# A change to a kernel

A Trainium2 kernel in raw Bass. Each change is traced through the code before it is run; then its result is given, and at the end why.

## The inputs

From the reference program:

~~~python
kernel_name = 'mk_flamingo_gated_d2_seqx_r8_71bb53'
~~~

The reference program's inputs, by name, type and shape:

~~~text
x: float32 [16, 64, 512]
ctx_1024: float32 [16, 64, 128]
_lenS2: int32 [16]
mask_SxS2_ff0: float32 [64, 64]
g_xattn: float32 [2]
g_ffn: float32 [2]
L0_xattn_L_sy: float32 [64, 64]
L0_xattn_L_gy_w: float32 [64, 128]
L0_xattn_L_gy_b: float32 [64]
L0_xattn_L_yy_w: float32 [512, 64]
L0_xattn_L_yy_b: float32 [512]
L0_xattn_L_ys: float32 [256, 512]
L0_xattn_L_ss: float32 [256, 64]
L0_xattn_L_gs_w: float32 [256, 128]
L0_xattn_L_gs_b: float32 [256]
L0_xattn_Wa_s: float32 [64, 64]
L0_xattn_Wa_h: float32 [64, 128]
L0_xattn_ba: float32 [64]
L0_xattn_conv_w: float32 [10, 1, 101]
L0_xattn_Wa_f: float32 [64, 10]
L0_xattn_va: float32 [64]
L0_ffn_gate_w: float32 [16, 512]
L0_ffn_bias: float32 [16]
L0_ffn_Wg: float32 [16, 256, 512]
L0_ffn_Wu: float32 [16, 256, 512]
L0_ffn_Wd: float32 [16, 512, 256]
L0_ffn_Sg: float32 [256, 512]
L0_ffn_Su: float32 [256, 512]
L0_ffn_Sd: float32 [512, 256]
L1_ffn_gate_w: float32 [16, 512]
L1_ffn_w_gate_up: float32 [16, 256, 512]
L1_ffn_w_down: float32 [16, 512, 128]
L1_ffn_shared_w_gate_up: float32 [1024, 512]
L1_ffn_shared_w_down: float32 [512, 512]
~~~

## The kernel

This version passes the check below. Parts that the changes do not touch are left out, as marked.

~~~python
from contextlib import ExitStack
import numpy as np
import concourse.bass as bass
from concourse import mybir
ALU = mybir.AluOpType
# ... lines 6 to 11 stand in the diff
P = 128
B, L, H = 16, 64, 512
T, D, HS = 64, 128, 64
A, FCH, KW = 64, 10, 101
NTOK = B * L
NT = NTOK // P
HC = H // P
PAD = 13
KWP = KW + 2 * PAD
NU = T // 2
# ... lines 22 to 38 stand in the diff
NEG = -1e30
def constants():
    p = np.arange(P)
    cols = {
        "ident": np.eye(P),
        "dmask": (p[:, None] // B == np.arange(8)[None, :]),
        "bsel": (p[:, None] % B == np.arange(B)[None, :]),
        "bdmask": (p[:, None] // T == np.arange(B)[None, :] // 8),
        "tcount": np.broadcast_to(np.arange(T)[None, :], (P, T)),
        "half": np.full((P, 2 * NT), -0.5),
# ... lines 49 to 63 left out
def build(nc, a, out, stage):
    _, where = constants()
    with ExitStack() as ctx:
        def sb(name, shape, dt=F32):
            return ctx.enter_context(nc.sbuf_tensor(name, shape, dt))
# ... lines 69 to 72 left out
        bank = [ps(f"bank{i}") for i in range(8)]
        const = sb("const", [P, sum(n for _, n in where.values())])
        def cn(name, rows=P):
            at, n = where[name]
            return const[0:rows, at:at + n]
        ident = cn("ident")
        xres = sb("xres", [P, NT, H])
        hid = sb("hid", [P, NT, H])
        hidT = sb("hidT", [P, HC, NTOK])
# ... lines 82 to 90 left out
        maskb = sb("maskb", [B, T])
        lys = sb("lys", [P, HC, 4 * HS])
        lss = sb("lss", [HS, 4 * HS])
        lgs = sb("lgs", [D, 4 * HS])
        gsb = sb("gsb", [HS, 4])
        wasT = sb("wasT", [HS, 2, A])
        wahT = sb("wahT", [D, A])
        bacol = sb("bacol", [P, 1])
        convp = sb("convp", [FCH, KWP])
        wafT = sb("wafT", [FCH, A])
        va2 = sb("va2", [P, 2])
        lgyT = sb("lgyT", [D, HS])
        lsyT = sb("lsyT", [HS, HS])
# ... lines 104 to 126 stand in the diff
        pact = sb("pact", [P, NU * B])
        th = sb("th", [P, NU * B])
# ... lines 129 to 138 stand in the diff
        lb = sb("lb", [HS, B])
        tc = sb("tc", [HS, B])
# ... lines 141 to 148 stand in the diff
        ga = [sb(f"ga{i}", [P, 256]) for i in range(2)]
# ... lines 150 to 157 stand in the diff
        sc2 = sb("sc2", [P, NT, E])
        smax = sb("smax", [P, NT])
        top8 = sb("top8", [P, NT, 8])
        idx8 = sb("idx8", [P, NT, 8], U32)
        idxf = sb("idxf", [P, NT * KM])
        onehot = sb("onehot", [P, NT * KM, E])
        ohs = sb("ohs", [P, NT * KM, E])
# ... lines 165 to 191 left out
        hd = [nc.dram_tensor(f"hid_d{m}", [NTOK, H], F32).ap() for m in range(2)]
        yd = [nc.dram_tensor(f"y_d{m}", [mo.NB * P, H], F32).ap() for m, mo in enumerate(MOES)]
        amask = sb("amask", [P, T])
        ctxD = sb("ctxD", [P, B, D])
        qb = [sb(f"qb{i}", [P, R * L]) for i in range(2)]
        kb = [sb(f"kb{i}", [P, G, T]) for i in range(2)]
        vb = [sb(f"vb{i}", [P, P]) for i in range(2)]
        sm = [sb(f"sm{i}", [P, G, T]) for i in range(2)]
        amax = [sb(f"amax{i}", [P, G]) for i in range(2)]
        ap_ = [encloc, pact]
# ... lines 202 to 217 stand in the diff
                  (lys[:, :, :], a["lysT"]), (lss[:, :], a["lssT"]), (lgs[:, :], a["lgsT"]), (gsb[:, :], a["gsb"]),
                  (wasT[:, 0, :], a["wasT"]), (wasT[:, 1, :], a["wasT"]), (wahT[:, :], a["wahT"]), (bacol[0:A, :], a["ba"]),
                  (bacol[A:P, :], a["ba"]), (wafT[:, :], a["wafT"]),
                  (lgyT[:, :], a["lgyT"]), (lsyT[:, :], a["lsyT"]), (gyb[:, :], a["gyb"]), (yyT[:, :], a["yyT"]),
                  (gates_g[:, :], a["gg"]), (gw[:, :, :, :], a["gw"]), (bias0[:, :], a["bias0"]),
                  (amask[0:T, :], a["amask"]), (amask[T:P, :], a["amask"]),
                  (ctxD[0:T, :, :], a["ctxD"]), (ctxD[T:P, :, :], a["ctxD"])]
        NW = len(WLOADS) + 3
        @block.sync
        def _(sp):
            for i in range(NT):
                sp.dma_start(xres[:, i, :], a["x"][i * P:(i + 1) * P, :]).then_inc(s["x_in"], 16)
            for dst, src in WLOADS:
                sp.dma_start(dst, src).then_inc(s["w_in"], 16)
            sp.wait_ge(s["init_rdy"], 1)
            sp.dma_start(convp[:, PAD:PAD + KW], a["convw"]).then_inc(s["w_in"], 16)
            sp.dma_start(va2[0:A, 1:2], a["va"]).then_inc(s["w_in"], 16)
            sp.dma_start(va2[A:P, 0:1], a["va"]).then_inc(s["w_in"], 16)
            sp.wait_ge(s["comb_rdy"], 1)
            sp.dma_start(comb_d[0:KWP, :], comb[0:KWP, :]).then_inc(s["comb_st"], 16)
            sp.wait_ge(s["comb_st"], 16)
            windows = bass.AP(comb_d.tensor, 0, [[A, T], [1, T * A]])
            for half in range(2):
                sp.dma_start(tr_f[half * T:(half + 1) * T, :], windows).then_inc(s["toep_in"], 16)
            def mixture(m):
                mo = MOES[m]
# ... lines 244 to 252 stand in the diff
                    sp.wait_ge(s["hid_rdy"], (2 * m + 1) * NT + i + 1)
                    sp.dma_start(hd[m][i * P:(i + 1) * P, :], hid[:, i, :]).then_inc(q("hid_st"), 16)
                sp.wait_ge(q("eb_rdy"), 1)
                sp.wait_ge(q("sh_o"), NT * mo.shared)
# ... lines 257 to 278 stand in the diff
                sp.wait_ge(s["f1_yg_used"], MOES[1].K * (i + 1))
                sp.dma_start(out[i * P:(i + 1) * P, :], xres[:, i, :]).then_inc(s["out_done"], 16)
            sp.wait_ge(s["out_done"], 16 * NT)
        @block.vector
        def _(v):
            ch = [0]
            def link(ins):
                ch[0] += 1
                ins.then_inc(s["dchain"], 1)
                v.wait_ge(s["dchain"], ch[0])
            v.memset(convp[:, :], 0.0)
# ... lines 290 to 297 stand in the diff
            v.memset(alr[:, :], 0.0).then_inc(s["alT_rdy"], 1)
            v.memset(alr2[:, :], 0.0).then_inc(s["s_rdy"], 1)
            def layernorm_stats():
                for i in range(NT):
                    ins = v.bn_stats(stats[:, i, :], xres[:, i, :])
                link(ins)
# ... lines 304 to 306 left out
                v.tensor_scalar(vareps[:, :], mv[:, :, 1], EPS, None, ALU.add).then_inc(s["stat_rdy"], 1)
            def layernorm_apply(n):
                v.wait_ge(s["rstd_rdy"], n)
                if n >= 3:
                    v.wait_ge(s["f0_hid_st"], 16 * NT)
                for i in range(NT):
                    src, dst = xres[:, i, :], hid[:, i, :]
                    if n == 3:
                        src = src.rearrange("p (g r d) -> p g r d", g=G, r=R)
                        dst = dst.rearrange("p (r g d) -> p g r d", g=G, r=R)
                    v.tensor_scalar(dst, src, mv[:, i, 0:1], rstd[:, i:i + 1], ALU.subtract,
                                    ALU.mult).then_inc(s["hid_rdy"], 1)
            def transposed(n):
                for i in range(NT):
                    v.wait_ge(s["tr_rdy"], (n - 1) * NT + i + 1)
                    src = bank[i % 2][:, :].rearrange("p (c t) -> p c t", c=HC)
                    if n == 3:
                        dst = hidT[:, :, :].rearrange("p c t -> p (c t)").rearrange(
# ... lines 325 to 327 left out
                        ins.then_inc(s["tr_used"], 1)
                    else:
                        v.tensor_copy(hidT[:, :, i * P:(i + 1) * P], src).then_inc(s["tr_used"], 1)
            v.wait_ge(s["x_in"], 16 * NT)
# ... lines 332 to 334 left out
            v.wait_ge(s["w_in"], 16 * NW)
# ... lines 336 to 339 left out
            for g in (0, 1, 3):
                v.tensor_scalar(lss[:, g * HS:(g + 1) * HS], lss[:, g * HS:(g + 1) * HS], 0.5, None, ALU.mult)
            link(v.memset(nmax[:, :], 0.0))
            v.tensor_scalar(maskb[:, :], cn("tcount", B), lens_f[:, 0:1], NEG, ALU.is_ge, ALU.mult).then_inc(s["w_ready"], 1)
            for n in range(8):
                g, hf = n // 2, n % 2
                v.wait_ge(s["pre_mm"], n + 1)
                v.tensor_scalar(pre[:, hf * 32:(hf + 1) * 32, g, :],
                                bank[n % 2][0:HS, :].rearrange("p (l b) -> p l b", b=B), gsb[:, g:g + 1],
                                2.0 if g == 2 else 1.0, ALU.add, ALU.mult).then_inc(s["pre_used"], 1)
# ... lines 350 to 357 stand in the diff
            v.tensor_tensor(ctx3[:, 2, :], ctxr[:, :], ctx3[:, 1, :], ALU.subtract).then_inc(s["ctx_rest"], 1)
            v.wait_ge(s["toep_hi"], 1)
            v.tensor_tensor(tr_f[T:P, :], tr_f[T:P, :], toepA[T:P, :], ALU.subtract).then_inc(s["toep_rest"], 1)
# ... lines 361 to 381 stand in the diff
                                cn("dmask").unsqueeze(1).unsqueeze(3).broadcast_to([P, 4, 8, 2]),
                                ALU.mult).then_inc(s["x_rdy"], 1)
                v.wait_ge(s["eb_rdy"], l + 1)
# ... lines 385 to 403 stand in the diff
                clink(v.scalar_tensor_tensor(lb[:, :], tg[:, 1, :], 1.0, c2[:, :], ALU.add, ALU.mult))
                v.scalar_tensor_tensor(c2[:, :], lb[:, :], 0.5, la[:, :], ALU.mult, ALU.add).then_inc(s["c2_rdy"], 1)
                v.wait_ge(s["tc_rdy"], l + 1)
                v.wait_ge(s["shist_rdy"], l + 1)
                v.scalar_tensor_tensor(s2[:, :], tg[:, 3, :], 1.0, tc[:, :], ALU.add, ALU.mult).then_inc(s["s_rdy"], 1)
                assert k[0] == PER
            ch[0] += L * PER
            for i in range(NT):
                v.wait_ge(s["y_mm"], i + 1)
                ins = v.scalar_tensor_tensor(xres[:, i, :], bank[i % 2][:, :], gates_g[:, 0:1], xres[:, i, :], ALU.mult,
                                             ALU.add)
                ins.then_inc(s["x1_rdy"], 1)
            v.wait_ge(s["x1_rdy"], NT)
            link(v.tensor_scalar(halfg[:, :], gates_g[:, :], 0.5, None, ALU.mult))
            def route(m):
                mo = MOES[m]
                K, NB, NK = mo.K, mo.NB, NT * mo.K
                q = lambda n: s[f"{mo.tag}_{n}"]
                g_ffn = gates_g[:, 2 + m:3 + m]
                if m == 0:
                    v.wait_ge(q("act_done"), 1)
# ... lines 425 to 427 left out
                else:
                    v.wait_ge(q("logit_mm"), 1)
# ... lines 430 to 472 left out
                v.tensor_scalar(ebi[:, 0:NB], ebf[:, 0:NB], float(E - 1), None, ALU.min).then_inc(q("eb_rdy"), 1)
# ... lines 474 to 498 left out
            def shared(m):
# ... lines 500 to 507 left out
                    v.tensor_tensor(zb[p_][:, :], ga[p_][:, :], hb[:, 256:512], ALU.mult).then_inc(q("sh_z"), 1)
                def outer(n):
                    p_ = n % 2
                    v.wait_ge(q("sh_zt"), n + 1)
                    v.tensor_copy(zT[p_][:, :, :], bank[2][:, 0:256].rearrange("p (c t) -> p c t", c=2)).then_inc(q("sh_ztr"), 1)
                    v.wait_ge(q("sh_o"), n + 1)
                    i = n % NT
                    if n >= NT:
                        v.wait_ge(q("sh_x"), n - NT + 1)
                    v.scalar_tensor_tensor(xres[:, i, :], bank[3 + p_][:, :], halfg[:, 2 + m:3 + m], xres[:, i, :],
                                           ALU.mult, ALU.add).then_inc(q("sh_x"), 1)
# ... lines 519 to 523 left out
            def experts(m):
                mo = MOES[m]
                I, IC = mo.I, mo.IC
                q = lambda n: s[f"{mo.tag}_{n}"]
                base = ch[0]
                def inner(b):
                    v.wait_ge(q("th_rdy"), b.n + 1)
                    v.scalar_tensor_tensor(ga[b.par][:, 0:I], gth[b.par][:, 0:I], 1.0, bank[2 + b.par][:, 0:I], ALU.add,
                                           ALU.mult).then_inc(s["dchain"], 1)
                    v.wait_ge(s["dchain"], base + 1 + b.n)
                    v.tensor_tensor(zb[b.par][:, 0:I], ga[b.par][:, 0:I], bank[2 + b.par][:, I:2 * I], ALU.mult).then_inc(q("z_rdy"), 1)
                def outer(b):
                    v.wait_ge(q("zt_mm"), b.n + 1)
                    v.tensor_copy(zT[b.par][:, 0:IC, :], bank[4][:, 0:I].rearrange("p (c t) -> p c t", c=IC)).then_inc(q("zt_rdy"), 1)
                def step(b, first=False):
                    if not first:
# ... lines 540 to 548 stand in the diff
                ch[0] += mo.NB
            def combine(m):
                mo = MOES[m]
                q = lambda n: s[f"{mo.tag}_{n}"]
                v.wait_ge(q("sh_x"), NT * mo.shared)
                for n in range(NT * mo.K):
                    i, k = n // mo.K, n % mo.K
                    v.wait_ge(q(f"yg_in{n % NYG}"), 16 * (n // NYG + 1))
                    if k > 0:
                        v.wait_ge(q("yg_used"), n)
                    ins = v.scalar_tensor_tensor(xres[:, i, :], yrow[n % NYG][:, :], wk[:, i, k:k + 1], xres[:, i, :],
                                                 ALU.mult, ALU.add)
                    ins.then_inc(q("yg_used"), 1)
                v.wait_ge(q("yg_used"), NT * mo.K)
            def attention():
                base = ch[0]
                def scores(n, par):
                    v.wait_ge(s["as_mm"], n + 1)
                    v.wait_ge(s["aexp_rdy"], n + 1)
                    sb_ = bank[par][:, :].rearrange("p (g t) -> p g t", g=G)
                    v.tensor_tensor(sm[par][:, :, :], sb_, amask[:, :].unsqueeze(1).broadcast_to([P, G, T]),
                                    ALU.add).then_inc(s["smx_rdy"], 1)
                    v.wait_ge(s["smx_rdy"], n + 1)
                    v.tensor_reduce(amax[par][:, :], sm[par][:, :, :], AX.X, ALU.max).then_inc(s["dchain"], 1)
                    v.wait_ge(s["dchain"], base + 1 + n)
                    v.tensor_tensor(sm[par][:, :, :], sm[par][:, :, :], amax[par][:, :].unsqueeze(2).broadcast_to([P, G, T]),
                                    ALU.subtract).then_inc(s["am_rdy"], 1)
                def norm(n, par, b, rp):
                    v.wait_ge(s["ao_mm"], n + 5)
                    v.reciprocal(arec[par][:, :], bank[4 + par][:, P:2 * P]).then_inc(s["ao_used"], 1)
                    v.wait_ge(s["ao_used"], 2 * n + 5)
                    dst = attT[:, :, :].rearrange("p r (l b) -> p b r l", b=B)[:, bass.ds(b, 1), 2 * rp:2 * rp + 2, :]
                    v.tensor_tensor(dst, bank[4 + par][:, 0:P].rearrange("p (x r l) -> p x r l", x=1, r=2),
                                    arec[par][:, :].rearrange("p (x r l) -> p x r l", x=1, r=2), ALU.mult).then_inc(s["ao_used"], 1)
                def step(n, q_, b, first=False, last=False):
                    if not last:
                        scores(n, q_ % 2)
                    if not first:
                        norm(n - 2, q_ % 2, b - 1, q_ % 2)
                N = 2 * B
                v.sem_inc(s["ao_used"], 4)
# ... lines 590 to 624 left out
        def _(g):
            def rstds(n):
                g.wait_ge(s["stat_rdy"], n)
                g.tensor_tensor(rstd[:, :], vareps[:, :], cn("half")[:, 0:NT], ALU.pow).then_inc(s["rstd_rdy"], 1)
# ... lines 629 to 641 left out
            def gathers(m):
# ... lines 643 to 646 left out
                for b in range(mo.NB):
                    g.wait_ge(q("xt_mm"), b + 1)
                    g.indirect_dma_start(out=xg[b % 2][:, :], out_offset=None, in_=hd[m],
                                         in_offset=bass.IndirectOffsetOnAxis(ap=tli[:, b:b + 1], axis=0)).then_inc(q(f"xg_in{b % 2}"), 16)
                for par in range(2):
                    g.wait_ge(q(f"ob_st{par}"), 16 * (mo.NB // 2 + 2 - par))
                for n in range(NT * mo.K):
                    if n >= NYG:
                        g.wait_ge(q("yg_used"), n - NYG + 1)
                    g.indirect_dma_start(out=yrow[n % NYG][:, :], out_offset=None, in_=yd[m],
                                         in_offset=bass.IndirectOffsetOnAxis(ap=sloti[:, n:n + 1], axis=0)).then_inc(q(f"yg_in{n % NYG}"), 16)
            def attention_operands():
                g.wait_ge(s["tr_used"], 3 * NT)
                qT = hidT[:, :, :].rearrange("p c t -> p (c t)").rearrange("p (b x) -> p b x", b=B)
                def batch(b, par):
                    g.wait_ge(s["ao_mm"], 2 * b + 2)
# ... lines 663 to 665 left out
                    g.tensor_tensor(vb[par][:, :], ctxD[:, bass.ds(b, 1), :].rearrange("p x y -> p (x y)"), cn("vmask"),
                                    ALU.mult).then_inc(s["qkv_rdy"], 1)
# ... lines 668 to 672 left out
            rstds(3)
            attention_operands()
            rstds(4)
            gathers(1)
        @block.scalar
        def _(c):
# ... lines 679 to 691 stand in the diff
                for n in range(4):
# ... lines 693 to 699 stand in the diff
                             scale=0.5).then_inc(s["tg_rdy"], 1)
                c.wait_ge(s["c2_rdy"], l + 1)
                c.activation(tc[:, :], c2[:, :], ACT.Tanh, scale=0.5).then_inc(s["tc_rdy"], 1)
            for n in range(2):
                c.wait_ge(s["yg_mm"], n + 1)
                c.activation(yg[0:HS, n * 512:(n + 1) * 512], bank[2 + n][0:HS, :], ACT.Tanh,
                             bias=gyb[:, 0:1]).then_inc(s["yg_rdy"], 1)
            def mixture(m):
                mo = MOES[m]
                I = mo.I
                q = lambda n: s[f"{mo.tag}_{n}"]
                lg = bank[6][:, 0:NT * E].rearrange("p (i e) -> p i e", e=E)
                if m == 0:
                    c.wait_ge(q("logit_mm"), 1)
                    c.activation(sc[:, :, :], lg, ACT.Tanh, scale=0.5).then_inc(q("act_done"), 1)
                else:
                    c.wait_ge(q("exp_in"), 1)
                    c.activation(sc[:, :, :], sc2[:, :, :], ACT.Exp).then_inc(q("act_done"), 1)
                for n in range(NT * mo.shared):
                    c.wait_ge(q("sh_mm"), n + 1)
                    if n >= 2:
                        c.wait_ge(q("sh_z"), n - 1)
                    c.activation(gth[n % 2][:, :], bank[n % 2][:, 0:256], ACT.Tanh, scale=0.5).then_inc(q("sh_th"), 1)
                def turned(b):
                    c.wait_ge(q("xt_mm"), b.n + 3)
                    c.copy(xgT[b.par][:, :, :], bank[b.par][:, :].rearrange("p (c t) -> p c t", c=HC)).then_inc(q("xt_rdy"), 1)
                def inner(b):
# ... lines 727 to 733 stand in the diff
                    if not last:
                        turned(b.next())
                    if not first:
                        out_(b.next(-1))
                    inner(b)
                for par in range(2):
                    c.sem_inc(q(f"ob_st{par}"), 16)
# ... lines 741 to 749 stand in the diff
            def attention():
                def probs(n, par):
                    c.wait_ge(s["am_rdy"], n + 1)
                    c.activation(ap_[par][:, :], sm[par][:, :, :].rearrange("p g t -> p (g t)"), ACT.Exp).then_inc(s["aexp_rdy"], 1)
                def turned(n, par):
                    c.wait_ge(s["at_mm"], n + 1)
                    c.copy(aT[par][:, :, :], bank[2 + par][:, :].rearrange("p (c t) -> p c t", c=4)).then_inc(s["aT_rdy"], 1)
                def step(n, q_, first=False, last=False):
                    if not last:
                        probs(n, q_ % 2)
                    if not first:
                        turned(n - 1, (q_ + 1) % 2)
                N = 2 * B
                c.sem_inc(s["aexp_rdy"], 2)
# ... lines 764 to 774 left out
        def _(t):
            def turn_hidden(n):
                for i in range(NT):
                    t.wait_ge(s["hid_rdy"], (n - 1) * NT + i + 1)
                    if i >= 2:
                        t.wait_ge(s["tr_used"], (n - 1) * NT + i - 1)
                    for c in range(HC):
                        ins = t.transpose(bank[i % 2][:, c * P:(c + 1) * P], hid[:, i, c * P:(c + 1) * P], ident)
                    ins.then_inc(s["tr_rdy"], 1)
            t.wait_ge(s["w_in"], 16 * NW)
            turn_hidden(1)
            t.wait_ge(s["w_ready"], 1)
            t.wait_ge(s["tr_used"], NT)
            for n in range(8):
                gi, hf = n // 2, n % 2
                if n >= 2:
                    t.wait_ge(s["pre_used"], n - 1)
                for c in range(HC):
                    ins = t.matmul(bank[n % 2][0:HS, :], lys[:, c, gi * HS:(gi + 1) * HS],
                                   hidT[:, c, hf * 512:(hf + 1) * 512], start=(c == 0), stop=(c == HC - 1))
                ins.then_inc(s["pre_mm"], 1)
            for t2 in range(2):
                ins = t.matmul(bank[2][t2 * A:(t2 + 1) * A, :], wahT[:, :], ctxT[:, 1 - t2:T:2, :], start=True, stop=True)
            ins.then_inc(s["enc_mm"], 1)
            t.matmul(bank[3][0:KWP, 0:A], convp[:, :], wafT[:, :], start=True, stop=True).then_inc(s["toep_mm"], 1)
# ... lines 800 to 846 stand in the diff
                t.matmul(bank[2 + n][0:HS, :], lgyT[:, :], ghist[:, n * 32:(n + 1) * 32, :], start=True, stop=False)
                t.matmul(bank[2 + n][0:HS, :], lsyT[:, :], shist[:, n * 32:(n + 1) * 32, :], start=False,
                         stop=True).then_inc(s["yg_mm"], 1)
            for i in range(NT):
                t.wait_ge(s["yg_rdy"], i // 4 + 1)
                if i >= 2:
                    t.wait_ge(s["x1_rdy"], i - 1)
                t.matmul(bank[i % 2][:, :], yg[:, i * P:(i + 1) * P], yyT[:, :], start=True, stop=True).then_inc(s["y_mm"], 1)
            def mixture(m):
                mo = MOES[m]
                I, IC, K, NB = mo.I, mo.IC, mo.K, mo.NB
                q = lambda n: s[f"{mo.tag}_{n}"]
                t.wait_ge(s["tr_used"], (2 * m + 2) * NT)
# ... lines 860 to 863 left out
                ins.then_inc(q("logit_mm"), 1)
                def sh_in(n):
                    h, i, p_ = n // NT, n % NT, n % 2
                    t.wait_ge(q("sw_in"), 32 * mo.shared)
                    if n >= 2:
                        t.wait_ge(q("sh_z"), n - 1)
# ... lines 870 to 872 left out
                    ins.then_inc(q("sh_mm"), 1)
                def sh_turn(n):
                    t.wait_ge(q("sh_z"), n + 1)
# ... lines 876 to 879 left out
                    ins.then_inc(q("sh_zt"), 1)
                def sh_out(n):
                    t.wait_ge(q("sh_ztr"), n + 1)
                    if n >= 2:
                        t.wait_ge(q("sh_x"), n - 1)
# ... lines 885 to 887 left out
                    ins.then_inc(q("sh_o"), 1)
                t.wait_ge(q("route_oh"), 1)
                rhs = msum[:, :, :].rearrange("p i e -> p (i e)")
                t.matmul(bank[7][:, 0:NT * E], cn("before"), rhs, start=True, stop=True)
                t.matmul(bank[7][:, NT * E:2 * NT * E], cn("ones"), rhs, start=True, stop=True).then_inc(q("pos_mm"), 1)
                for n in range(NT * K):
                    t.wait_ge(q("hot_rdy"), n + 1)
                    t.matmul(bank[6][:, 0:2 * NB], lowhot[n % 4][:, :], highhot[n % 4][:, :, 0:NB], start=(n == 0),
                             stop=(n == NT * K - 1)).then_inc(q("hot_mm"), 1)
# ... lines 897 to 901 left out
                        sh_in(n)
                    if n >= 1:
                        sh_out(n - 1)
                def turn(b):
                    t.wait_ge(q(f"xg_in{b.par}"), 16 * (b.h + 1))
                    for c in range(HC):
# ... lines 908 to 917 stand in the diff
                    t.wait_ge(q("z_rdy"), b.n + 1)
                    for c in range(IC):
                        ins = t.transpose(bank[4][:, c * P:(c + 1) * P], zb[b.par][:, c * P:(c + 1) * P], ident)
                    ins.then_inc(q("zt_mm"), 1)
                def outer(b):
# ... lines 923 to 929 stand in the diff
                        turn(b.next())
                    if not first:
                        zturn(b.next(-1))
                    inner(b)
# ... lines 934 to 945 stand in the diff
                outer(Turn(0, NB - 1))
            def attention():
                def scores(n, par, bpar, b, rp):
                    t.wait_ge(s["qkv_rdy"], b + 1)
                    t.matmul(bank[par][:, :], qb[bpar][:, rp * P:(rp + 1) * P], kb[bpar][:, :, :], start=True,
                             stop=True).then_inc(s["as_mm"], 1)
                def turn(n, par):
                    t.wait_ge(s["aexp_rdy"], n + 3)
                    for c in range(4):
                        ins = t.transpose(bank[2 + par][:, c * P:(c + 1) * P], ap_[par][:, c * P:(c + 1) * P], ident)
                    ins.then_inc(s["at_mm"], 1)
                def values(n, par, bpar):
                    t.wait_ge(s["aT_rdy"], n + 1)
                    t.wait_ge(s["ao_used"], 2 * n + 2)
# ... lines 960 to 965 left out
                    ins.then_inc(s["ao_mm"], 1)
                def step(n, q_, b, bq, scr=True, trn=True, val=True):
                    if scr:
                        scores(n, q_ % 2, bq % 2, b, q_ % 2)
                    if trn:
                        turn(n - 1, (q_ + 1) % 2)
                    if val:
                        values(n - 2, q_ % 2, (bq + 1) % 2)
                N = 2 * B
                t.sem_inc(s["ao_mm"], 4)
# ... lines 976 to 996 left out
def up_layout(w):
    n, rows, _ = w.shape
    return w.reshape(n, rows, HC, P).transpose(0, 3, 2, 1)
def down_layout(w):
    n, _, inner = w.shape
# ... lines 1002 to 1049 left out
~~~

## The check

Each version is built for the chip and then run in the instruction-level simulator with its race detector on. The run must end, and the outputs must be finite and agree with the reference within bounds. A version can fail by a data race, a semaphore race, a deadlock, NaN or inf, wrong values, a read of memory that it has not written, or a refusal by the build. The simulator fills memory that was never written with NaN and refuses most reads of bytes that still belong to an earlier tile. The race detector takes semaphore waits and drains, with what follows from them, as order. Queue order serves between TensorE's matmuls and transposes, except in the row-tile case below; on another engine it does not order a compute instruction's write after an earlier compute instruction's read, whatever the distance. It also counts as data races, when nothing orders them, two engines on one PSUM bank and 32-partition quadrant, reads included; two matmuls from different row tiles of one tiling mode into one bank and quadrant; and two Pool instructions in which different Q7 cores both read or both write the same 16 partitions, the cores being counted from each operand's start partition. A wait on an engine's compute instruction covers its earlier compute instructions. Most reads of SBUF or PSUM bytes last written under another tensor's name are refused, padding included.

## Change 1, to the kernel above

~~~diff
--- before.py
+++ after.py
@@ -6,6 +6,7 @@
 ACT = mybir.ActivationFunctionType
 AX = mybir.AxisListType
 F32 = mybir.dt.float32
+F16 = mybir.dt.float16
 BF16 = mybir.dt.bfloat16
 I32 = mybir.dt.int32
 U32 = mybir.dt.uint32
@@ -22,17 +23,20 @@
 E = 16
 G, R, HD = 8, 4, 16
 EPS = 1e-5
+PSCALE = 1024.0
 class Moe:
     def __init__(self, tag, inter, top, shared):
         self.tag, self.I, self.K, self.shared = tag, inter, top, shared
         self.IC = inter // P
         self.NB = NTOK * top // P + E - 1
-        assert self.NB % 2 == 1
+        assert self.NB % 4 == 3
 class Turn:
     def __init__(self, j, c):
-        self.j, self.c, self.par = j, c, c % 2
-        self.n = 2 * j + c
-        self.h = j + c // 2
+        self.j, self.c = j, c
+        self.par, self.slot = c % 2, c % 4
+        self.n = 4 * j + c
+        self.h = 2 * j + c // 2
+        self.q = j + c // 4
     def next(self, d=1):
         return Turn(self.j, self.c + d)
 MOES = [Moe("f0", 256, 4, 1), Moe("f1", 128, 2, 2)]
@@ -104,23 +108,22 @@
         gyb = sb("gyb", [HS, 1])
         yyT = sb("yyT", [HS + 1, H])
         comb = sb("comb", [P, A])
-        tr_f = sb("tr_f", [P, T * A])
-        toep_w = sb("toep_w", [P, T * A])
+        region = sb("region", [P, 3 * 4096])
+        tr_f = region[:, 4096:8192]
+        toep_w = region[:, 0:4096]
         toepA = toep_w[:, 0:2048].bitcast(BF16)
         toepB = toep_w[:, 2048:4096].bitcast(BF16)
         ctx3 = sb("ctx3", [P, 3, 8 * D], BF16)
         ctxr = sb("ctxr", [P, 8 * D])
         comb_d = nc.dram_tensor("comb_d", [P + T, A], F32).ap()
         enc = sb("enc", [P, NU * B])
-        pre_yrow = sb("pre_yrow", [P, L * 4 * B])
-        pre = pre_yrow[0:HS, :].rearrange("p (l g b) -> p l g b", l=L, g=4)
+        pre = region[0:HS, 8192:12288].rearrange("p (l g b) -> p l g b", l=L, g=4)
         ghist = sb("ghist", [D, L, B])
         shist = sb("shist", [HS, L + 1, B])
         prebuf = sb("prebuf", [HS, 4, B])
         s2 = sb("s2", [HS, B])
         c2 = sb("c2", [HS, B])
-        al3 = sb("al3", [P, 3, B], BF16)
-        al2 = sb("al2", [P, B], BF16)
+        al2 = sb("al2", [P, 2, B], F16)
         alr = sb("alr", [P, B])
         alr2 = sb("alr2", [P, B])
         encloc = sb("encloc", [P, NU * B])
@@ -129,10 +132,10 @@
         xexp = sb("xexp", [P, 4, 8, 2])
         nmax = sb("nmax", [B, 1])
         psum_e = sb("psum_e", [B, 1])
-        prob = sb("prob", [B, 2 * T])
+        prob = sb("prob", [B, T])
         rinv = sb("rinv", [B, 1])
         pn = sb("pn", [P, 2 * T])
-        ae = sb("ae", [P, 3, B], BF16)
+        ae = sb("ae", [P, 2, B], F16)
         gT = sb("gT", [D, B])
         tg = sb("tg", [HS, 4, B])
         la = sb("la", [HS, B])
@@ -141,8 +144,8 @@
         yg = sb("yg", [HS + 1, NTOK])
         gw = sb("gw", [P, 2, HC, E])
         bias0 = sb("bias0", [P, E])
-        wbuf1 = [toep_w[:, i * 2048:(i + 1) * 2048].rearrange("p (c n) -> p c n", c=HC) for i in range(2)]
-        wbuf2 = [pre_yrow[:, 2048 + i * 1024:2048 + (i + 1) * 1024].rearrange("p (c n) -> p c n", c=2) for i in range(2)]
+        wbuf1 = [region[:, i * 3072:i * 3072 + 2048].rearrange("p (c n) -> p c n", c=HC) for i in range(4)]
+        wbuf2 = [region[:, i * 3072 + 2048:(i + 1) * 3072].rearrange("p (c n) -> p c n", c=2) for i in range(4)]
         xg = [sb(f"xg{i}", [P, H]) for i in range(2)]
         xgT = [sb(f"xgT{i}", [P, HC, P]) for i in range(2)]
         gth = [sb(f"gth{i}", [P, 256]) for i in range(2)]
@@ -150,8 +153,8 @@
         zb = [sb(f"zb{i}", [P, 256]) for i in range(2)]
         zT = [sb(f"zT{i}", [P, 2, P]) for i in range(2)]
         ob = [sb(f"ob{i}", [P, H]) for i in range(2)]
-        NYG = 4
-        yrow = [pre_yrow[:, i * H:(i + 1) * H] for i in range(NYG)]
+        NYG = 8
+        yrow = [hidT[:, i // 2, (i % 2) * H:(i % 2 + 1) * H] for i in range(NYG)]
         NBM = MOES[0].NB
         KM = MOES[0].K
         sc = sb("sc", [P, NT, E])
@@ -202,16 +205,17 @@
         aT = [x[:, :].rearrange("p (c t) -> p c t", c=4) for x in (enc, th)]
         arec = [sb(f"arec{i}", [P, P]) for i in range(2)]
         attT = tr_f[:, :].rearrange("p (r t) -> p r t", r=R)
+        LOC2 = [bank[0], bank[7]]
         LOC, SW, E8, EB, AT, GT, RG = bank[0], bank[1], bank[2], bank[3], bank[4], bank[5], bank[6]
-        names = """x_in w_in dchain achain pchain rstd_rdy hid_rdy tr_rdy tr_used pre_mm pre_used toep_mm comb_rdy comb_st toep_in toep_hi toep_rest ctx_hi ctx_rest alparts_rdy
+        names = """x_in w_in dchain achain  rstd_rdy hid_rdy tr_rdy tr_used pre_mm pre_used toep_mm comb_rdy comb_st toep_in toep_hi toep_rest ctx_hi ctx_rest
         enc_mm enc_used w_ready init_rdy loc_rdy sw_rdy pact_rdy th_rdy e8_rdy x_rdy eb_rdy nmax_rdy p_rdy r_rdy at_rdy ae_rdy
         alT_rdy gt_rdy gT_rdy rg_rdy tg_rdy c2_rdy tc_rdy s_rdy prebuf_rdy ghist_rdy shist_rdy pb_free
-        yg_mm yg_rdy y_mm x1_rdy out_done stat_rdy halfg_rdy
-        qkv_rdy as_mm as_used smx_rdy am_rdy aexp_rdy at_mm aT_rdy ao_mm ao_used attb_mm att_x""".split()
+        yg_mm yg_rdy y_mm x1_rdy out_done stat_rdy
+        qkv_rdy as_mm  smx_rdy am_rdy aexp_rdy at_mm aT_rdy ao_mm ao_used attb_mm att_x""".split()
         for mo in MOES:
-            names += [f"{mo.tag}_{n}" for n in """hid_st logit_mm logit_act act_done exp_in route_oh pos_mm lists_rdy hot_rdy hot_mm hot_used
-            list_rdy eb_rdy w_in0 w_in1 xg_in0 xg_in1 xt_mm xt_rdy h_mm th_rdy a_used z_rdy zt_mm zt_rdy o_mm ob_rdy ob_st0 ob_st1
-            sw_in sh_mm sh_th sh_z sh_zt sh_ztr sh_o sh_x yg_in0 yg_in1 yg_in2 yg_in3 yg_used""".split()]
+            names += [f"{mo.tag}_{n}" for n in """hid_st logit_mm  act_done exp_in route_oh pos_mm  hot_rdy hot_mm
+            list_rdy eb_rdy w_in0 w_in1 w_in2 w_in3 xg_in0 xg_in1 xt_mm xt_rdy h_mm th_rdy  z_rdy zt_mm zt_rdy o_mm ob_rdy ob_st0 ob_st1
+            sw_in sh_mm sh_th sh_z sh_zt sh_ztr sh_o sh_x yg_in0 yg_in1 yg_in2 yg_in3 yg_in4 yg_in5 yg_in6 yg_in7 yg_used""".split()]
         s = {n: sem(n) for n in names}
         block = ctx.enter_context(nc.Block())
         WLOADS = [(const[:, :], a["const"]), (ctxT[:, :, :], a["ctxT"]), (ctxP[:, :, :], a["ctxP"]), (lens_i[:, :], a["lens"]),
@@ -244,9 +248,9 @@
                 q = lambda n: s[f"{mo.tag}_{n}"]
                 for h in range(mo.shared):
                     if m == 0:
-                        sp.wait_ge(s["gt_rdy"], L)
+                        sp.wait_ge(s["loc_rdy"], 2 * L + 1)
                     else:
-                        sp.wait_ge(s["f0_o_mm"], 2 + MOES[0].NB)
+                        sp.wait_ge(s["f0_o_mm"], 4 + MOES[0].NB)
                     sp.dma_start(wbuf1[h][:, :, :], a[f"s1_{m}"][h]).then_inc(q("sw_in"), 16)
                     sp.dma_start(wbuf2[h][:, :, :], a[f"s2_{m}"][h]).then_inc(q("sw_in"), 16)
                 for i in range(NT):
@@ -257,22 +261,23 @@
                 def weights(b):
                     sp.wait_ge(q("o_mm"), b.n + 1)
                     e = sp.value_load(ebi[0:1, bass.ds(b.n, 1)], min_val=0, max_val=E - 1)
-                    sp.dma_start(wbuf1[b.par][:, :, 0:2 * mo.I], a[f"w1_{m}"][bass.ds(e, 1)].rearrange("x p c n -> (x p) c n")).then_inc(q(f"w_in{b.par}"), 16)
-                    sp.dma_start(wbuf2[b.par][:, 0:mo.IC, :], a[f"w2_{m}"][bass.ds(e, 1)].rearrange("x p c n -> (x p) c n")).then_inc(q(f"w_in{b.par}"), 16)
+                    sp.dma_start(wbuf1[b.slot][:, :, 0:2 * mo.I], a[f"w1_{m}"][bass.ds(e, 1)].rearrange("x p c n -> (x p) c n")).then_inc(q(f"w_in{b.slot}"), 16)
+                    sp.dma_start(wbuf2[b.slot][:, 0:mo.IC, :], a[f"w2_{m}"][bass.ds(e, 1)].rearrange("x p c n -> (x p) c n")).then_inc(q(f"w_in{b.slot}"), 16)
                 def store(b):
                     sp.wait_ge(q("ob_rdy"), b.n + 2)
                     sp.dma_start(yd[m][bass.ds(b.n * P, P), :], ob[b.par][:, :]).then_inc(q(f"ob_st{b.par}"), 16)
-                def step(b, last=False):
-                    if not last:
-                        weights(b.next())
+                def step(b, more=True):
+                    if more:
+                        weights(b.next(3))
                     store(b)
-                weights(Turn(0, 0))
+                for c_ in range(3):
+                    weights(Turn(0, c_))
                 step(Turn(0, 0))
-                with sp.Fori(0, (mo.NB - 3) // 2) as j:
-                    step(Turn(j, 1))
-                    step(Turn(j, 2))
-                step(Turn(0, mo.NB - 2))
-                step(Turn(0, mo.NB - 1), last=True)
+                with sp.Fori(0, (mo.NB - 7) // 4) as j:
+                    for c_ in range(1, 5):
+                        step(Turn(j, c_))
+                for n in range(mo.NB - 6, mo.NB):
+                    step(Turn(0, n), more=n + 3 < mo.NB)
             mixture(0)
             mixture(1)
             for i in range(NT):
@@ -290,8 +295,7 @@
             link(v.memset(va2[:, :], 0.0))
             v.memset(s2[:, :], 0.0)
             v.memset(c2[:, :], 0.0)
-            v.memset(al3[:, :, :], 0.0)
-            v.memset(al2[:, :], 0.0)
+            v.memset(al2[:, :, :], 0.0)
             v.memset(pn[:, :], 0.0)
             link(v.memset(yg[HS:HS + 1, :], 1.0))
             v.memset(prebuf[:, 0, 0:1], 0.0).then_inc(s["init_rdy"], 1)
@@ -350,8 +354,9 @@
             v.wait_ge(s["enc_mm"], 1)
             v.tensor_scalar(enc[:, :], bank[2][:, :], bacol[:, 0:1], None, ALU.add).then_inc(s["enc_used"], 1)
             v.wait_ge(s["toep_mm"], 1)
-            v.tensor_copy(comb[0:KWP, :], bank[3][0:KWP, 0:A]).then_inc(s["comb_rdy"], 1)
+            v.tensor_scalar(comb[0:KWP, :], bank[3][0:KWP, 0:A], 1.0 / PSCALE, None, ALU.mult).then_inc(s["comb_rdy"], 1)
             cflat = ctxP[:, :, :].rearrange("p j d -> p (j d)")
+            v.tensor_scalar(cflat, cflat, 1.0 / PSCALE, None, ALU.mult).then_inc(s["ctx_rest"], 1)
             v.wait_ge(s["ctx_hi"], 1)
             v.tensor_tensor(ctxr[:, :], cflat, ctx3[:, 0, :], ALU.subtract).then_inc(s["ctx_rest"], 1)
             v.wait_ge(s["ctx_hi"], 2)
@@ -361,21 +366,24 @@
             v.wait_ge(s["toep_hi"], 2)
             v.tensor_tensor(toepB[T:P, :], tr_f[T:P, :], toepA[T:P, :], ALU.subtract).then_inc(s["toep_rest"], 1)
             base = ch[0]
-            PER = 7
+            PER = 6
             with v.Fori(0, L) as l:
                 k = [0]
                 def clink(ins):
                     k[0] += 1
                     ins.then_inc(s["dchain"], 1)
                     v.wait_ge(s["dchain"], base + l * PER + k[0])
-                v.wait_ge(s["loc_rdy"], l + 1)
-                clink(v.tensor_tensor(encloc[:, :], enc[:, :], LOC[:, :], ALU.add))
-                v.wait_ge(s["sw_rdy"], l + 1)
-                for c in range(4):
-                    sl = slice(c * P, (c + 1) * P)
-                    v.tensor_tensor(pact[:, sl].rearrange("p (u b) -> p u b", b=B),
-                                    encloc[:, sl].rearrange("p (u b) -> p u b", b=B),
-                                    SW[:, 0:B].unsqueeze(1).broadcast_to([P, 8, B]), ALU.add).then_inc(s["pact_rdy"], 1)
+                for half in range(2):
+                    v.wait_ge(s["loc_rdy"], 2 * l + half + 1)
+                    sl = slice(half * 256, (half + 1) * 256)
+                    clink(v.tensor_tensor(encloc[:, sl], enc[:, sl], LOC2[half][:, 0:256], ALU.add))
+                    if half == 0:
+                        v.wait_ge(s["sw_rdy"], l + 1)
+                    for c in (2 * half, 2 * half + 1):
+                        sl = slice(c * P, (c + 1) * P)
+                        v.tensor_tensor(pact[:, sl].rearrange("p (u b) -> p u b", b=B),
+                                        encloc[:, sl].rearrange("p (u b) -> p u b", b=B),
+                                        SW[:, 0:B].unsqueeze(1).broadcast_to([P, 8, B]), ALU.add).then_inc(s["pact_rdy"], 1)
                 v.wait_ge(s["e8_rdy"], l + 1)
                 v.tensor_tensor(xexp[:, :, :, :],
                                 E8[:, 0:8].rearrange("p (c t) -> p c t", c=4).unsqueeze(2).broadcast_to([P, 4, 8, 2]),
@@ -385,19 +393,16 @@
                 v.tensor_reduce(nmax[:, :], EB[0:B, 0:T], AX.X, ALU.max, negate=True).then_inc(s["nmax_rdy"], 1)
                 v.wait_ge(s["p_rdy"], l + 1)
                 clink(v.reciprocal(rinv[:, :], psum_e[:, :]))
-                v.tensor_scalar(pn[0:B, :], prob[:, :], rinv[:, 0:1], 2.0, ALU.mult, ALU.mult).then_inc(s["r_rdy"], 1)
+                v.tensor_scalar(pn[0:B, :].rearrange("p (r t) -> p r t", r=2), prob[:, :].unsqueeze(1).broadcast_to([B, 2, T]),
+                                rinv[:, 0:1], PSCALE, ALU.mult, ALU.mult).then_inc(s["r_rdy"], 1)
                 v.wait_ge(s["at_rdy"], l + 1)
-                clink(v.tensor_copy(al3[:, 0, :], AT[:, 0:B]))
-                clink(v.tensor_tensor(alr[:, :], AT[:, 0:B], al3[:, 0, :], ALU.subtract))
-                clink(v.tensor_copy(al3[:, 1, :], alr[:, :]))
-                clink(v.tensor_tensor(al3[:, 2, :], alr[:, :], al3[:, 1, :], ALU.subtract))
-                v.tensor_tensor(ae[:, :, :], al3[:, :, :], cn("bdmask").unsqueeze(1).broadcast_to([P, 3, B]),
+                clink(v.tensor_copy(al2[:, 0, :], AT[:, 0:B]))
+                clink(v.tensor_tensor(al2[:, 1, :], AT[:, 0:B], al2[:, 0, :], ALU.subtract))
+                v.tensor_tensor(ae[:, :, :], al2[:, :, :], cn("bdmask").unsqueeze(1).broadcast_to([P, 2, B]),
                                 ALU.mult).then_inc(s["ae_rdy"], 1)
-                v.tensor_copy(al2[0:T, :], al3[0:T, 2, :])
-                v.tensor_copy(al2[T:P, :], al3[T:P, 0, :]).then_inc(s["alT_rdy"], 1)
                 v.wait_ge(s["gt_rdy"], l + 1)
                 v.wait_ge(s["ghist_rdy"], l + 1)
-                v.tensor_reduce(gT[:, :], GT[:, 0:3 * B].rearrange("p (s b) -> p b s", s=3), AX.X,
+                v.tensor_reduce(gT[:, :], GT[:, 0:2 * B].rearrange("p (s b) -> p b s", s=2), AX.X,
                                 ALU.add).then_inc(s["gT_rdy"], 1)
                 v.wait_ge(s["tg_rdy"], l + 1)
                 v.scalar_tensor_tensor(la[:, :], tg[:, 0, :], 1.0, tg[:, 2, :], ALU.add, ALU.mult)
@@ -540,9 +545,9 @@
                         outer(b.next(-1))
                     inner(b)
                 step(Turn(0, 0), first=True)
-                with v.Fori(0, (mo.NB - 3) // 2) as j:
-                    step(Turn(j, 1))
-                    step(Turn(j, 2))
+                with v.Fori(0, (mo.NB - 3) // 4) as j:
+                    for c_ in range(1, 5):
+                        step(Turn(j, c_))
                 step(Turn(0, mo.NB - 2))
                 step(Turn(0, mo.NB - 1))
                 outer(Turn(0, mo.NB - 1))
@@ -679,13 +684,12 @@
             c.preload_act_table(ACT.Tanh)
             c.wait_ge(s["w_in"], 16 * NW)
             c.activation(gates_g[:, :], gates_g[:, :], ACT.Tanh).then_inc(s["achain"], 1)
+            c.wait_ge(s["ctx_rest"], 1)
             c.copy(ctx3[:, 0, :], ctxP[:, :, :].rearrange("p j d -> p (j d)")).then_inc(s["ctx_hi"], 1)
-            c.wait_ge(s["ctx_rest"], 1)
+            c.wait_ge(s["ctx_rest"], 2)
             c.copy(ctx3[:, 1, :], ctxr[:, :]).then_inc(s["ctx_hi"], 1)
             c.wait_ge(s["toep_in"], 32)
             c.copy(toepA[:, :], tr_f[:, :]).then_inc(s["toep_hi"], 1)
-            c.wait_ge(s["toep_hi"], 1)
-            c.copy(toepB[0:T, :], toepA[0:T, :]).then_inc(s["achain"], 1)
             c.wait_ge(s["toep_rest"], 1)
             c.copy(toepA[T:P, :], tr_f[T:P, :]).then_inc(s["toep_hi"], 1)
             with c.Fori(0, L) as l:
@@ -693,7 +697,7 @@
                     c.wait_ge(s["pact_rdy"], 4 * l + n + 1)
                     c.activation(th[:, n * P:(n + 1) * P], pact[:, n * P:(n + 1) * P], ACT.Tanh).then_inc(s["th_rdy"], 1)
                 c.wait_ge(s["nmax_rdy"], l + 1)
-                c.activation(prob[:, :], EB[0:B, 0:2 * T], ACT.Exp, bias=nmax[:, 0:1],
+                c.activation(prob[:, :], EB[0:B, 0:T], ACT.Exp, bias=nmax[:, 0:1],
                              accum_out=psum_e[:, :]).then_inc(s["p_rdy"], 1)
                 c.wait_ge(s["rg_rdy"], l + 1)
                 c.activation(tg[:, :, :], RG[0:HS, 0:4 * B].rearrange("p (g b) -> p g b", g=4), ACT.Tanh,
@@ -727,7 +731,7 @@
                     c.wait_ge(q("h_mm"), b.n + 1)
                     c.activation(gth[b.par][:, 0:I], bank[2 + b.par][:, 0:I], ACT.Tanh, scale=0.5).then_inc(q("th_rdy"), 1)
                 def out_(b):
-                    c.wait_ge(q("o_mm"), b.n + 3)
+                    c.wait_ge(q("o_mm"), b.n + 5)
                     c.wait_ge(q(f"ob_st{b.par}"), 16 * (b.h + 1))
                     c.mul(ob[b.par][:, :], bank[5][:, :], 0.5).then_inc(q("ob_rdy"), 1)
                 def step(b, first=False, last=False):
@@ -741,9 +745,9 @@
                 c.sem_inc(q("ob_rdy"), 1)
                 turned(Turn(0, 0))
                 step(Turn(0, 0), first=True)
-                with c.Fori(0, (mo.NB - 3) // 2) as j:
-                    step(Turn(j, 1))
-                    step(Turn(j, 2))
+                with c.Fori(0, (mo.NB - 3) // 4) as j:
+                    for c_ in range(1, 5):
+                        step(Turn(j, c_))
                 step(Turn(0, mo.NB - 2))
                 step(Turn(0, mo.NB - 1), last=True)
                 out_(Turn(0, mo.NB - 1))
@@ -800,47 +804,52 @@
             t.wait_ge(s["pre_used"], 8)
             t.wait_ge(s["enc_used"], 1)
             t.wait_ge(s["comb_rdy"], 1)
-            t.wait_ge(s["ctx_rest"], 2)
+            t.wait_ge(s["ctx_rest"], 3)
             t.wait_ge(s["toep_rest"], 2)
-            t.wait_ge(s["achain"], 2)
             t.transpose(bank[7][0:B, 0:B], ident[0:B, 0:B], ident[0:B, 0:B]).then_inc(s["pb_free"], 1)
+            def locations(us):
+                for u in us:
+                    w = slice((NU - 1 - u) * P, (NU - u) * P)
+                    dst = LOC2[u // 16][:, (u % 16) * B:(u % 16 + 1) * B]
+                    t.matmul(dst, toepA[:, w], al2[:, 0, :], start=True, stop=False)
+                    t.matmul(dst, toepA[:, w], al2[:, 1, :], start=False, stop=False)
+                    ins = t.matmul(dst, toepB[T:P, w], al2[T:P, 0, :], start=False, stop=True)
+                return ins
+            t.wait_ge(s["alT_rdy"], 1)
+            locations(range(0, 16)).then_inc(s["loc_rdy"], 1)
             with t.Fori(0, L) as l:
-                t.wait_ge(s["alT_rdy"], l + 1)
-                for u in range(NU):
-                    w = slice((NU - 1 - u) * P, (NU - u) * P)
-                    for k, (part, m) in enumerate([(toepA, al3[:, 0, :]), (toepA, al3[:, 1, :]), (toepB, al2[:, :])]):
-                        ins = t.matmul(LOC[:, u * B:(u + 1) * B], part[:, w], m, start=(k == 0), stop=(k == 2))
-                ins.then_inc(s["loc_rdy"], 1)
+                locations(range(16, NU)).then_inc(s["loc_rdy"], 1)
                 t.wait_ge(s["prebuf_rdy"], l + 1)
                 t.wait_ge(s["s_rdy"], l + 1)
                 t.matmul(SW[:, 0:B], wasT[:, :, :].rearrange("p r a -> p (r a)"), s2[:, :], start=True,
                          stop=True).then_inc(s["sw_rdy"], 1)
-                t.matmul(RG[0:HS, 0:4 * B], ident[0:HS, 0:HS], prebuf[:, :, :].rearrange("p g b -> p (g b)"), start=True, stop=False)
-                for g in range(4):
-                    ins = t.matmul(RG[0:HS, g * B:(g + 1) * B], lss[:, g * HS:(g + 1) * HS], s2[:, :], start=False, stop=False)
-                ins.then_inc(s["pb_free"], 1)
-                t.matmul(EB[0:B, 0:2 * T], ident[0:B, 0:B], maskb[:, :].unsqueeze(1).broadcast_to([B, 2, T]), start=True, stop=False)
+                t.matmul(EB[0:B, 0:T], ident[0:B, 0:B], maskb[:, :], start=True, stop=False)
                 for n in range(4):
                     t.wait_ge(s["th_rdy"], 4 * l + n + 1)
                     ins = t.matmul(E8[:, 2 * n:2 * n + 2], th[:, n * P:(n + 1) * P], va2[:, :], start=True, stop=True)
                 ins.then_inc(s["e8_rdy"], 1)
                 t.wait_ge(s["x_rdy"], l + 1)
-                t.matmul(EB[0:B, 0:2 * T], cn("bsel"),
-                         xexp[:, :, :, :].rearrange("p c u t -> p (c u t)").unsqueeze(1).broadcast_to([P, 2, T]), start=False,
+                t.matmul(EB[0:B, 0:T], cn("bsel"), xexp[:, :, :, :].rearrange("p c u t -> p (c u t)"), start=False,
                          stop=True).then_inc(s["eb_rdy"], 1)
+                t.matmul(RG[0:HS, 0:4 * B], ident[0:HS, 0:HS], prebuf[:, :, :].rearrange("p g b -> p (g b)"), start=True, stop=False)
+                for g in range(4):
+                    ins = t.matmul(RG[0:HS, g * B:(g + 1) * B], lss[:, g * HS:(g + 1) * HS], s2[:, :], start=False, stop=False)
+                ins.then_inc(s["pb_free"], 1)
                 t.wait_ge(s["r_rdy"], l + 1)
                 t.transpose(AT[:, 0:P], pn[:, :], ident).then_inc(s["at_rdy"], 1)
                 t.wait_ge(s["ae_rdy"], l + 1)
                 for j in range(8):
                     for k in range(3):
-                        ins = t.matmul(GT[:, 0:3 * B].rearrange("p (s b) -> p s b", s=3)[:, :, j:B:8],
+                        ins = t.matmul(GT[:, 0:2 * B].rearrange("p (s b) -> p s b", s=2)[:, :, j:B:8],
                                        ctx3[:, k, j * D:(j + 1) * D], ae[:, :, j:B:8], start=(k == 0), stop=(k == 2))
                 ins.then_inc(s["gt_rdy"], 1)
+                locations(range(0, 6))
                 t.wait_ge(s["gT_rdy"], l + 1)
                 for g in range(4):
                     ins = t.matmul(RG[0:HS, g * B:(g + 1) * B], lgs[:, g * HS:(g + 1) * HS], gT[:, :], start=False,
                                    stop=(g == 3))
                 ins.then_inc(s["rg_rdy"], 1)
+                locations(range(6, 16)).then_inc(s["loc_rdy"], 1)
             t.wait_ge(s["ghist_rdy"], L + 1)
             t.wait_ge(s["shist_rdy"], L)
             for n in range(2):
@@ -908,10 +917,10 @@
                         ins = t.transpose(bank[b.par][:, c * P:(c + 1) * P], xg[b.par][:, c * P:(c + 1) * P], ident)
                     ins.then_inc(q("xt_mm"), 1)
                 def inner(b):
-                    t.wait_ge(q(f"w_in{b.par}"), 32 * (b.h + 1))
+                    t.wait_ge(q(f"w_in{b.slot}"), 32 * (b.q + 1))
                     t.wait_ge(q("xt_rdy"), b.n + 1)
                     for c in range(HC):
-                        ins = t.matmul(bank[2 + b.par][:, 0:2 * I], xgT[b.par][:, c, :], wbuf1[b.par][:, c, 0:2 * I], start=(c == 0),
+                        ins = t.matmul(bank[2 + b.par][:, 0:2 * I], xgT[b.par][:, c, :], wbuf1[b.slot][:, c, 0:2 * I], start=(c == 0),
                                        stop=(c == HC - 1))
                     ins.then_inc(q("h_mm"), 1)
                 def zturn(b):
@@ -923,7 +932,7 @@
                     t.wait_ge(q("zt_rdy"), b.n + 1)
                     t.wait_ge(q("ob_rdy"), b.n + 1)
                     for c in range(IC):
-                        ins = t.matmul(bank[5][:, :], zT[b.par][:, c, :], wbuf2[b.par][:, c, :], start=(c == 0), stop=(c == IC - 1))
+                        ins = t.matmul(bank[5][:, :], zT[b.par][:, c, :], wbuf2[b.slot][:, c, :], start=(c == 0), stop=(c == IC - 1))
                     ins.then_inc(q("o_mm"), 1)
                 def step(b, first=False, last=False):
                     if not last:
@@ -934,12 +943,12 @@
                     if not first:
                         outer(b.next(-1))
                 t.sem_inc(q("xt_mm"), 2)
-                t.sem_inc(q("o_mm"), 2)
+                t.sem_inc(q("o_mm"), 4)
                 turn(Turn(0, 0))
                 step(Turn(0, 0), first=True)
-                with t.Fori(0, (NB - 3) // 2) as j:
-                    step(Turn(j, 1))
-                    step(Turn(j, 2))
+                with t.Fori(0, (NB - 3) // 4) as j:
+                    for c_ in range(1, 5):
+                        step(Turn(j, c_))
                 step(Turn(0, NB - 2))
                 step(Turn(0, NB - 1), last=True)
                 zturn(Turn(0, NB - 1))
~~~

### Trace

1. Hunks in order.
- `F16` and `PSCALE`; `NB % 4 == 3`; `Turn` gains `slot`, `q`, with `n = 4j+c`.
- `region` [P, 12288] now holds `toep_w` (0:4096), `tr_f` (4096:8192) and `pre` (8192:12288). `al2`/`ae` become fp16 pairs.
- `prob` halves to T columns.
- `wbuf1`/`wbuf2`: four slots of 3072 columns over `region`. `yrow`: eight slots in `hidT`.
- `LOC2` = banks 0 and 7; the semaphore list is edited.
- SP: shared loads wait on `loc_rdy` 2L+1 or `f0_o_mm` 4+NB; expert loads run three ahead.
- DVE: scaling of `comb` and `ctxP`, `ctx_rest`; PER 6; split `encloc`; shorter alpha chain.
- ACT: `ctx_rest` thresholds, a removed `toepB` copy, `prob` over T, `out_` at n+5.
- TE: `locations` pipelined across trips, RG moved, `w_in` by slot, `o_mm` seeded with 4.
- Expert loops on every engine are unrolled by 4.

2. Loop arithmetic. NB is 1024*4/128+15 = 47 for f0 and 1024*2/128+15 = 31 for f1; both leave 3 modulo 4. Compute engines: step 0, then (47-3)/4 = 11 trips covering 1..44, then 45, 46. SP: step 0, ten trips covering 1..40, then 41..46, with loads 3..46 issued by `weights(b.next(3))`. For f1 the compute trips cover 1..28, then 29, 30. All turns are covered once.

3. Can a weight load overwrite a slot in use? `weights(b)` waits `o_mm >= n+1`. With the seed of 4, the output of turn n-4 brings `o_mm` to 4+(n-3) = n+1. Turn 4 therefore waits for turn 0's output. The last, 46, waits for 47, which turn 42 supplies. TE waits `w_in{slot} >= 32*(q+1)`: turn 5 has slot 1, q 1, value 64. `out_` at n+5 matches the new seed. This closes.

4. Do the `LOC2` counts and banks hold? Before the loop, `locations(range(0, 16))` makes `loc_rdy` 1; trip 0 makes 2 (bank 7), and its end makes 3 (bank 0). DVE waits `2*l + half + 1`: 1 and 2 in trip 0, 65 and 66 in trip 32, 127 and 128 in trip 63. The end value is 129 = 2L+1, SP's threshold. TE's early bank 0 write follows `ae_rdy`, a DVE instruction after both `encloc` reads, so PSUM reads are covered. `al2` is rewritten after `at_rdy`, which TE issues after its earlier location reads. Each group of three matmuls is contiguous in its columns, so a later `start=True` clears only bits of finished groups. The `toepB[T:P]` matmul is the only 64-row tile in these banks; the rest there have 128 rows, apart from the earlier 16-row transpose. Closed.

5. PER: `clink` on two `encloc` halves, `rinv`, two `al2` writes and `lb` is 6, matching the assert.

6. `ctx_rest`: scaling gives 1, `ctxr` 2, the third part 3. ACT waits 1 then 2, TE waits 3. `ctx_hi` 1 follows scaling, so DVE's read of `cflat` is ordered. `toep_rest` 2 follows `toep_hi` 2, so dropping TE's `achain` wait loses nothing needed here. Numerically, 1/1024 on `ctxP` and `comb` is undone by 1024 in `pn`; fp16 holds at most 1024 there, and two parts carry about 22 bits. Whether bf16 stationary with fp16 moving is accepted the Trainium skill does not say; no printed line refuses it.

7. RG moved after EB: `s2` and `prebuf` stay unchanged until the trip's `tg`, and `pb_free` still rises once per trip. No cycle appears.

8. `yrow` in `hidT`: gathers follow all `ob_st` stores, which follow the TE logits and shared matmuls. DVE consumes rows under `yg_used` before rewriting `hidT` at n == 3. This closes on the printed lines.

9. Now the aliasing of `region`. For m == 0, slot 0 (0:3072) lies over `toep_w`, and the wait `loc_rdy >= 2L+1` covers its last reads. Slots 1 and 2 wait for `eb_rdy` and `sh_o`, well after the recurrent loop.

10. Who else lives in `region`? The context line `attT = tr_f[:, :].rearrange("p (r t) -> p r t", r=R)` puts `attT` in region columns 4096:8192. DVE's `norm` writes it in attention: `v.tensor_tensor(dst, ...)` with `dst` taken from `attT`. Attention stands between the mixtures: the third layernorm is permuted for it, Pool runs `attention_operands()` then `rstds(4)` and `gathers(1)`, and SP's mixture(1) stores wait on `hid_rdy` 3*NT+i+1.

11. Which slots does mixture(1) prefetch, and when? f1 has `shared` 2. SP opens with, for h = 0 and 1, only `sp.wait_ge(s["f0_o_mm"], 4 + MOES[0].NB)`, that is 51, reached at f0's last expert output, before attention. Then h = 1 loads `wbuf1[1]` = columns 3072:5120 and `wbuf2[1]` = 5120:6144. Columns 4096:6144 of these are `attT` rows r = 0 and 1, on all 128 partitions.

12. Is the DMA ordered against the attention writes? Its completion raises `f1_sw_in`, awaited by TE in `sh_in` with `32 * mo.shared`, inside mixture(1), after attention. The waits in DVE's `norm` are `ao_mm` and `ao_used`, fed by TE and DVE; neither follows `f1_sw_in`. In the other direction, SP's `f0_o_mm` wait is satisfied before `attT` is written. So nothing orders the DMA writes and DVE writes of the same bytes. In the old layout shared weights sat in `toep_w` and `pre_yrow`, disjoint from `tr_f`, so the early prefetch was harmless.

13. Even where the DMA lands first, attention then overwrites half the shared weights of h = 1, giving wrong values too. The unordered pair exists on every schedule and is met during attention, before outputs are compared. The forecast is a data race on `region` columns 4096:6144. The main rival is a build refusal over mixed 16-bit operands, which nothing printed supports.

Verdict before the run: it fails with a data race (chance of passing: 4 in 100).

### Result

The version failed with a data race.

~~~text
RaceCondition: Single-core race (core 0)
WRITE(region) without proper synchronization with prior op WRITE(region) that updates f1_sw_in to 48, but this WRITE only waited on f1_sw_in >= 0. The prior op is SDMA packets on HWDGE queue of SP (qSPDynamicHW) engines 0,1,2,3,4,5,6,7,8,9,10,11,12,13,14,15 (#192 on engine 0).
Prior Instruction I-426 :  SP DMACopy wait:S[f0_o_mm]>=51 out=[dt.float32@region_set+3072:[[12288, 128], [1, 2048]]] in=[dt.float32@in_s1_1_set+262144:[[2048, 128], [1, 2048]]] queue=qSPDynamicHW mode=Copy oob_is_err=True cce_op=AluOpType.bypass single_packet=False ant_dge_precooked=True  update:S[f1_sw_in]+=16
Current Instruction I-1552 : DVE TensorTensor out=[dt.float32@region_set:R[DVE_tmp_1559][[12288, 128], [16, 128]]] in=[dt.float32@bank4_set:[[512, 128], [1, 128]], dt.float32@arec0_set:[[128, 128], [1, 128]]] op=AluOpType.mult  update:S[ao_used]++1
~~~

## Trying a fix

Steps 10 to 13 found it: I-426 is the h = 1 load of `wbuf1[1]`, region columns 3072:5120, and I-1552 is `norm` writing `attT` in 4096:8192. Moving `attT` to 6144:10240 clears slots 0 and 1 and keeps the early prefetch.

~~~diff
--- before.py
+++ after.py
@@ -205,5 +205,5 @@
         aT = [x[:, :].rearrange("p (c t) -> p c t", c=4) for x in (enc, th)]
         arec = [sb(f"arec{i}", [P, P]) for i in range(2)]
-        attT = tr_f[:, :].rearrange("p (r t) -> p r t", r=R)
+        attT = region[:, 6144:10240].rearrange("p (r t) -> p r t", r=R)
         LOC2 = [bank[0], bank[7]]
         LOC, SW, E8, EB, AT, GT, RG = bank[0], bank[1], bank[2], bank[3], bank[4], bank[5], bank[6]
~~~

Shared loads fill columns 0:6144 and `attT` takes 6144:10240, so they no longer meet. Slots 2 and 3 under it are free after f0's last expert output, and f1 expert loads wait for `f1_eb_rdy` and `f1_sh_o`, which follow attention. No count or space total changes. What remains is a fault the race hid: wrong values from the fp16 split, or a left-out line likely using that space. A pass is likely. Chance of passing: 87 in 100.

The patched version passed the check.

The run confirms that, with `attT` at 6144:10240, no fault remains that the check sees, and the fp16 split agrees within bounds; the patched version was not run on a chip. The patch cures the fault by separating the bytes and adds no wait. It gives up nothing of the change: four slots and the early prefetch stay. Holding both of SP's h = 1 loads until after the last read of `attT` would also serve (not run), at the cost of that overlap. The lines that read `attT` are left out, so that these reads end before the f1 expert loads is borne out by the passing run and not by the printed code.

## Why change 1 failed

The rule that decides the case is on the Trainium skill's architecture page: engines synchronise only through semaphores. The message shows that none served here: the DMA raises `f1_sw_in` to 48, and the DVE write had waited for it only to be at least 0. Before the change the shared weights lay in `toep_w` and `pre_yrow`, separate tensors from `tr_f`, so the early prefetch needed no order against attention.

On a chip (not run) harm is likely: an early DMA loses its weights to attention, and one landing after `attT` is written and before it is read spoils `attT`.

The trace in hindsight. Steps 10 to 12 decided it, and the message confirms them.

Step 13 is false in "overwrites half the shared weights of h = 1": columns 4096:6144 are 2048 of the slot's 3072, two thirds (half of `wbuf1[1]`, all of `wbuf2[1]`).

The doubt over bf16 with fp16 operands is settled for the checker: the failing version built and ran, and the patched version keeps those matmuls and passes. Step 8 leaned partly on left-out lines for the logit and shared matmuls. Step 7 did so for `prebuf`: the lines that wait on `pb_free` and refill `prebuf` in the loop are not printed, so its claim that `prebuf` stays unchanged until `tg` has no printed support. Two asides are too wide, without effect on the verdict: step 1's "on every engine" does not hold for Pool, whose `gathers` keeps its plain `for b in range(mo.NB)`, and step 4's "the rest there have 128 rows" passes over the 65-row `yg` matmuls into bank 0 after the loop.

To carry over. When separate tensors are merged into one region and slots are re-cut, list every alias of the old names, such as `attT` on `tr_f`, and see that, wherever a new slot shares bytes with such an alias, each write to one, a DMA's included, is ordered against the other's reads and writes; otherwise keep their bytes apart.
